# Symmetrised depthwise convolution with channel normalisation and a sign-weight feed-forward block

A Trainium2 kernel in raw Bass, and a series of changes to it. Each change is traced through the code, then its result is given.

The images are cut into sixteen tiles, each a half of an image pair, and thirty-two jobs normalise first x and then x1, the sum of x and the convolution of the normalised x. The compute engines run the same sequence of slots, mostly through `slot`, which starts each stage of a job at a fixed lag, so one slot holds stages of several neighbouring jobs. The x tiles arrive by DMA in the three slots of `STG`, are transposed by the vector engine in `bring`, and from tile 4 on land in the four-deep ring `DV`, whose reuse `slot_free` guards with `ln["lo"]`. The tensor engine forms channel sums and convolves with band matrices in three chunks, and afterwards thirty half-image tiles go through the feed-forward part in groups of six. Counting semaphores such as `xb`, `ld_x`, `ln`, `free` and `fin` order all of this.

## The inputs

The reference program's inputs, by name, type and shape:

~~~text
x: float32 [16, 192, 32, 32]
L0_conv_weight: float32 [192, 1, 7, 7]
L0_ffn_W1: float32 [768, 192]
L0_ffn_b1: float32 [768]
L0_ffn_W2: float32 [192, 768]
L0_ffn_b2: float32 [192]
~~~

## The kernel

This version passes the check below. Parts that the changes do not touch are left out, as marked.

~~~python
import concourse.bass as bass
from concourse import mybir
from contextlib import ExitStack
F32 = mybir.dt.float32
F16 = mybir.dt.float16
ALU = mybir.AluOpType
ACT = mybir.ActivationFunctionType
AX = mybir.AxisListType
RMAX = bass.bass_isa.ReduceOp.max
P = 128
B, C, H, W = 16, 192, 32, 32
PIX = H * W
HID = 4 * C
KS, PAD = 7, 3
GROUPS = 5
C1 = C - P
PAIRS = B // 2
CHUNKS = (2, 3, 3)
FIRST = (0, CHUNKS[0], CHUNKS[0] + CHUNKS[1])
QW = 32
HALF = PIX // 2
QTR = HALF // 2
HROWS = H // 2
TILES = B
JOBS = 2 * TILES
TW = 3 * HALF
NST = 3 * HROWS
DEV = 4
CUN = 4
UNITS = 32 // CUN
SLOT0 = (2 * CHUNKS[0] + 3, 2 * (CHUNKS[0] + CHUNKS[1]) + 3, TILES + 2 * CHUNKS[0])
SLOTF = TILES + 2 * (CHUNKS[0] + CHUNKS[1])
WITH = tuple(z - a for a, z in zip(SLOT0, SLOT0[1:] + (SLOTF,)))
PW = 3 * PIX
XSC, WSC = 16.0, 256.0
QB, QEPS = 128.0, 1e-5
CLIP = 127.99999237060547
HSC = 256.0
MT = HID // P
MH = MT // 2
RP1 = HID // GROUPS // 3
RP2 = C // GROUPS
FT = (B // GROUPS * GROUPS) * 2
GT = FT // GROUPS
LAST = FT - GT
OW = HALF + QTR
YR, Y2R = 8, 8
LAGA = GT
LAG2 = LAGA + 1
LAGE = LAG2 + 1
LAGF = LAGE + GT
LEAD = 2
RW = 64
PREP = 3 + 2 + MT
KP = 2 * KS
def build(nc, x, cw, w1, b1, w2, b2, out):
    ctx = ExitStack()
    with ctx:
        arena = ctx.enter_context(nc.sbuf_tensor("arena", [P, 51712], F32))
        def view(at, words, dt=F32):
            v = arena[:, at:at + words]
            return v if dt == F32 else v.bitcast(dt)
        def sb(name, shape, dt=F32):
            return ctx.enter_context(nc.sbuf_tensor(name, shape, dt))
        def sem(name):
            return ctx.enter_context(nc.semaphore(name))
        ker_d = nc.dram_tensor("ker_d", (C // 2, RW, 2 * KP), F16).ap()
        band_d = nc.dram_tensor("band_d", (C // 2, QW, QW * 2 * KP), F16).ap()
        wt_d = nc.dram_tensor("wt_d", (P, 2 * HID + MT * C), F16).ap()
        x1_d = nc.dram_tensor("x1_d", (B, C, PIX), F32).ap()
        tn_d = nc.dram_tensor("tn_d", (B, C, PIX), F32).ap()
# ... lines 72 to 78 left out
        def split_pairs(at, pairs):
            return [view(at + e * pairs * PW // 2, pairs * PW // 2, F16)
                    .rearrange("p (k s h i) -> p k s h i", k=pairs, s=3, h=H) for e in range(2)]
        XC = [view(a, k * PW).rearrange("p (k s n) -> p k s n", k=k, s=3)
              for a, k in zip((R0, R1, R2), CHUNKS)]
        XN = [split_pairs(a, k) for a, k in zip((R1, R2, R3), CHUNKS)]
        BD = view(A2, A3 - A2, F16).rearrange("p (g r c j k) -> p g r c j k", g=2, r=2, c=P, j=2)
        STG = view(A3, 3 * TW).rearrange("p (r s n) -> p r s n", r=3, s=3)
        DV = view(0, DEV * TW).rearrange("p (r s n) -> p r s n", r=DEV, s=3)
# ... lines 88 to 100 left out
        WTN = 2 * HID + MT * C
        at = A2
        def weights(v):
            return (v[:, 0:HID], v[:, HID:2 * HID], v[:, 2 * HID:WTN].rearrange("p (m c) -> p m c", m=MT))
        wtb = view(R3, WTN // 2, F16)
        W1P, W1Q, W2P = weights(wtb)
        TAW = view(at, 2 * HALF).rearrange("p (r n) -> p r n", r=2)
        TA = view(at, 2 * HALF, F16).rearrange("p (r n) -> p r n", r=2)
        at += 2 * HALF
        TB = view(at, 2 * (HALF + 1), F16).rearrange("p (r n) -> p r n", r=2)
        at += 2 * (HALF + 1) + 2
        HI = view(at, MT * HALF, F16).rearrange("p (r m n) -> p r m n", r=2, m=MT)
        at += MT * HALF
        WT = view(at, WTN // 2, F16)
# ... lines 115 to 117 left out
        Y = view(R0, YR * MT * HALF).rearrange("p (r m n) -> p r m n", r=YR, m=MT)
        assert R0 + YR * MT * HALF == R2
        Y2 = view(R2, Y2R * OW).rearrange("p (r n) -> p r n", r=Y2R)
        XO = view(R2 + Y2R * OW, 2 * OW).rearrange("p (r n) -> p r n", r=2)
        assert (Y2R + 2) * OW <= A2 - R2
        assert LAST % YR == 0 and GT == YR - 2 and GT * OW <= 2 * MT * HALF
        SPARE = view(R0 + GT * MT * HALF, GT * OW).rearrange("p (r n) -> p r n", r=GT)
# ... lines 125 to 133 left out
        MU = sb("MU", [P, 2, NST])
        SD = sb("SD", [P, 2, NST])
        RS = sb("RS", [P, 2, NST])
# ... lines 137 to 141 left out
        bank = [ctx.enter_context(nc.psum_tensor(f"bank{i}", [P, 512], F32)) for i in range(5)]
        sqp = ctx.enter_context(nc.psum_tensor("sqp", [P, TW], F32))
# ... lines 144 to 178 left out
        block = ctx.enter_context(nc.Block())
        def xslab(t, dram):
            k, cols = t // 2, slice((t % 2) * HALF, (t % 2 + 1) * HALF)
            return (dram[2 * k:2 * k + 2, 0:P, cols].rearrange("b c n -> c b n"),
                    dram[2 * k, P:C, cols], dram[2 * k + 1, P:C, cols])
        def load_x(eng, t, slot):
            a, lo, hi = xslab(t, x)
            eng.dma_start(STG[:, slot, 0:2, :], a).then_inc(ld_x[slot], 16)
            eng.dma_start(STG[0:C1, slot, 2, :], lo).then_inc(ld_x[slot], 16)
            eng.dma_start(STG[C1:P, slot, 2, :], hi).then_inc(ld_x[slot], 16)
        def store_tile(eng, t, dst, slot, done):
            a, lo, hi = xslab(t, dst)
            eng.dma_start(a, STG[:, slot, 0:2, :]).then_inc(done, 16)
            eng.dma_start(lo, STG[0:C1, slot, 2, :]).then_inc(done, 16)
            eng.dma_start(hi, STG[C1:P, slot, 2, :]).then_inc(done, 16)
        def chunk_of(t):
            c = max(c for c in range(3) if t // 2 >= FIRST[c])
            return c, t // 2 - FIRST[c]
        def xtile(t):
            c, k = chunk_of(t)
            return XC[c][:, k, :, (t % 2) * HALF:(t % 2 + 1) * HALF]
        def dev(n):
            return DV[:, n % DEV]
        def source(n):
            return dev(n) if 2 * CHUNKS[0] <= n < TILES else xtile(n % TILES)
        def brings(n):
            return n >= TILES + 2 * CHUNKS[0]
        def brought(n):
            return n + 1 if n < TILES else n + 1 - 2 * CHUNKS[0]
        def slot_free(eng, n):
            if n >= DEV:
                eng.wait_ge(ln["lo"], n - DEV + 1)
        def slot(n, stages, channel=None, after=()):
            for i, (stage, lag) in enumerate(stages):
                if 0 <= n - lag < JOBS:
                    stage(n - lag)
                for j in range(CUN):
                    if channel and after[j] == i:
                        channel(j)
        def part(n, e):
            if n < TILES:
                (c, k), h0 = chunk_of(n), (n % 2) * HROWS
                return XN[c][e][:, k, :, h0:h0 + HROWS, :]
            return xtile(n - TILES).bitcast(F16).rearrange("p s (h i e) -> p s h i e", i=QW, e=2)[:, :, :, :, e]
        def rows(v):
            return v.rearrange("p s (h i) -> p s h i", i=QW)
        def per_row(v, par):
            return v[:, par, :].rearrange("p (s h) -> p s h", s=3).unsqueeze(3).to_broadcast([P, 3, HROWS, QW])
        def channel(v, i):
            return v[:, :, :, :, i:i + 1] if isinstance(i, int) else v[:, :, :, :, bass.ds(i, 1)]
        def conv_words(g, chunk, i):
            ns, pairs = 2 - g, CHUNKS[chunk]
            at = 2 * g * pairs * H
            v = XC[chunk][:, :, 2 * g:2 * g + ns, :].rearrange("p k s (h i) -> p k s h i", i=QW)
            return channel(v, i).rearrange("p k s h o -> p k (s h o)"), \
                cps[i % CUN][:, at:at + pairs * ns * H].rearrange("p (k n) -> p k n", k=pairs)
        def low_half(u):
            return Y[:, u % YR, :, :].bitcast(F16).rearrange("p m (n e) -> p m n e", e=2)[:, :, :, 0]
        def low_parts(u):
            if u < LAST:
                return (slice(0, MH), slice(MH, MT)), None
            return (slice(0, 2), slice(2, 4)), slice(4, MT)
        def result(u):
            if u < LAST:
                return XO[:, u % 2, :]
            return SPARE[:, u - LAST, :]
        def halves(dram, b, cols):
            return [dram[b, P:C, cols.start + e * QTR:cols.start + (e + 1) * QTR] for e in range(2)]
        def next_x(eng, n):
            if brings(n + 1) and n + 1 < JOBS:
                eng.wait_ge(xb, brought(n))
                load_x(eng, n + 1 - TILES, 2)
        def results(eng, n):
            if TILES <= n < JOBS:
                eng.wait_ge(xt, n - TILES + 1)
                store_tile(eng, n - TILES, x1_d, 0, st_x1)
            if TILES <= n - 4 < JOBS:
                eng.wait_ge(tt, n - TILES - 3)
                store_tile(eng, n - TILES - 4, tn_d, 1, st_tn)
        @block.sync
        def _(sp):
            sp.dma_start(kraw, cw.rearrange("(p s) o a b -> p (s o) a b", s=2)).then_inc(ld_k, 16)
            for t in range(3):
                load_x(sp, t, t)
            sp.wait_ge(ker_step, 12)
            sp.dma_start(ker_d, kpad.rearrange("p t s k -> p t (s k)")).then_inc(st_ker, 16)
            for g in range(GROUPS):
                sp.dma_start(w1f[0:RP1, g, :], w1[g * 3 * RP1:(g + 1) * 3 * RP1, :]
                             .rearrange("(p r) c -> p (r c)", r=3)).then_inc(ld_w, 16)
                sp.dma_start(w2f[0:RP2, g, :], w2[g * RP2:(g + 1) * RP2, :]).then_inc(ld_w, 16)
            sp.wait_ge(st_ker, 16)
            for n in range(4):
                m0, mn, step = n * (C // 8), C // 8, 2 * KP
                src = bass.AP(ker_d.tensor, (m0 * RW + QW - 1) * step, [[RW * step, mn], [-step, QW], [1, QW * step]])
                sp.dma_start(band_d[m0:m0 + mn, :, :], src).then_inc(st_band, 16)
            sp.dma_start(b1s[:, :], b1.rearrange("(m p) -> p m", p=P), allow_slow_non_contiguous=True).then_inc(ld_b, 16)
            sp.dma_start(b2s[:, 0:1], b2[0:P].rearrange("(p o) -> p o", o=1)).then_inc(ld_b, 16)
            for e in range(2):
                sp.dma_start(b2s[e * C1:(e + 1) * C1, 1:2], b2[P:C].rearrange("(p o) -> p o", o=1)).then_inc(ld_b, 16)
            for t in range(3, SLOT0[0] + 2):
                sp.wait_ge(xb, t - 2)
                load_x(sp, t, t % 3)
            sp.wait_ge(st_band, 64)
            sp.wait_ge(zeroed, 1)
            def load_bands(pair, r, done):
                if done is not None:
                    sp.wait_ge(conv, done)
                for q in range(4):
                    quads = band_d.rearrange("(q m) w n -> q m w n", q=C // QW)[q::4 + q % 2 - q]
                    at = slice(pair, pair + 1) if isinstance(pair, int) else bass.ds(pair, 1)
                    src = quads[0:2, at, :, :].rearrange("g o w n -> w (g o) n")
                    dst = BD[q * QW:(q + 1) * QW, :, r, q * QW:(q + 1) * QW, :, :].rearrange("p g c j k -> p g (c j k)")
                    sp.dma_start(dst, src).then_inc(ld_band[r], 16)
            for r in range(2):
                load_bands(r, r, None)
            for chunk in range(3):
                with sp.Fori(1 if chunk == 0 else 0, UNITS) as m:
                    for r in range(2):
                        load_bands(2 * m + r, r, 4 * m + 2 * r - 2 + 32 * chunk)
            def load_tokens(s):
                b, half, cols = s // 2, s % 2, slice((s % 2) * HALF, (s % 2 + 1) * HALF)
                sp.wait_ge(st_tn, 48 * (b // 2 * 2 + half + 1))
                if s >= 2:
                    sp.wait_ge(mm1, MT * (s - 1))
                sp.dma_start(TAW[:, s % 2, :], tn_d[b, 0:P, cols]).then_inc(ld_ta[s % 2], 16)
                src = tn_d[b, P:C, cols].bitcast(F16)
                sp.dma_start(TB[0:C1, s % 2, 1:1 + 2 * HALF], src).then_inc(ld_ta[s % 2], 16)
                sp.dma_start(TB[C1:P, s % 2, 0:2 * HALF], src).then_inc(ld_ta[s % 2], 16)
            def load_x1(u):
                b, half, cols = u // 2, u % 2, slice((u % 2) * HALF, (u % 2 + 1) * HALF)
                here = ld_xo[u % 2] if u < LAST else ld_xl
                sp.wait_ge(st_x1, 48 * (b // 2 * 2 + half + 1))
                if 2 <= u < LAST:
                    sp.wait_ge(st_o[u % 2], 48 * (u // 2))
                sp.dma_start(result(u)[:, 0:HALF], x1_d[b, 0:P, cols]).then_inc(here, 16)
                for e, src in enumerate(halves(x1_d, b, cols)):
                    sp.dma_start(result(u)[e * C1:(e + 1) * C1, HALF:OW], src).then_inc(here, 16)
            def store(u):
                b, cols = u // 2, slice((u % 2) * HALF, (u % 2 + 1) * HALF)
                sp.wait_ge(fin, u + 1)
                sp.dma_start(out[b, 0:P, cols], result(u)[:, 0:HALF]).then_inc(st_o[u % 2], 16)
                for e, dst in enumerate(halves(out, b, cols)):
                    sp.dma_start(dst, result(u)[e * C1:(e + 1) * C1, HALF:OW]).then_inc(st_o[u % 2], 16)
            sp.wait_ge(conv, 3 * QW)
            sp.wait_ge(st_wt, 16)
            sp.dma_start(WT, wt_d[:, :]).then_inc(ld_wt, 16)
            for s in range(-LEAD, FT + LAGF + 1):
                n = SLOTF + LEAD + s
                next_x(sp, n)
                results(sp, n)
                if 0 <= s + 2 < FT:
                    load_tokens(s + 2)
                if 0 <= s - LAGF - 1 < FT:
                    store(s - LAGF - 1)
                if s == LAST + LAG2 + 1:
                    sp.wait_ge(mm2[1], LAST)
                    for u in range(LAST, FT):
                        load_x1(u)
                if 0 <= s - LAGF + 1 < LAST:
                    if s - LAGF + 1 == 0:
                        sp.wait_ge(tt, TILES)
                    load_x1(s - LAGF + 1)
                if s == LAGF:
                    sp.wait_ge(st_x1, 48 * TILES)
                    sp.dma_start(out[B - 1, :, :], x1_d[B - 1, :, :]).then_inc(st_tail, 16)
            sp.wait_ge(st_tail, 16)
            for e in range(2):
                sp.wait_ge(st_o[e], 48 * (FT // 2))
            sp.wait_ge(st_tn, 48 * TILES)
        @block.gpsimd
        def _(pool):
            pool.memset(ident[:, :], 0.0).then_inc(consts, 1)
            pool.memset(sumlo[:, :], 0.0).then_inc(consts, 1)
            pool.memset(sumhi[:, :], 0.0).then_inc(consts, 1)
            pool.memset(sumall[:, :], 0.0).then_inc(consts, 1)
            pool.memset(ones, 1.0).then_inc(consts, 1)
            pool.memset(eps[:, 0:1], 1e-6 / (XSC * XSC)).then_inc(consts, 1)
            pool.memset(eps[:, 1:2], 1e-5 / (XSC * XSC)).then_inc(consts, 1)
            n = 7
            pool.wait_ge(consts, n)
            pool.affine_select(out=ident[:, :], in_=ident[:, :], compare_op=ALU.not_equal, fill=1.0, base=0,
                               pattern=[[-1, P]], channel_multiplier=1).then_inc(consts, 1)
            n += 1
            for q in range(4):
                for m in (sumall, sumlo if q < 2 else sumhi):
                    v = m[:, :].rearrange("p (a b) -> p a b", b=QW)
                    pool.affine_select(out=v, in_=v, compare_op=ALU.not_equal, fill=1.0, base=-q * QW,
                                       pattern=[[0, 4], [-1, QW]], channel_multiplier=1).then_inc(consts, 1)
                    n += 1
                    pool.wait_ge(consts, n)
            pool.memset(view(A2, A3 - A2), 0.0).then_inc(zeroed, 1)
            def centre(n):
                pool.wait_ge(ln["mu"], n + 1)
                slot_free(pool, n)
                pool.tensor_tensor(out=rows(dev(n)), in0=rows(source(n)), in1=per_row(MU, n % 2),
                                   op=ALU.subtract).then_inc(ln["d"], 1)
            def scale(n):
                pool.wait_ge(ln["r"], n + 1)
                v = rows(dev(n))
                pool.tensor_tensor(out=v, in0=v, in1=per_row(RS, n % 2), op=ALU.mult).then_inc(ln["xn"], 1)
            def low(n):
                if n >= TILES:
                    pool.wait_ge(ln["hi"], n + 1)
                    pool.tensor_tensor(out=part(n, 1), in0=rows(dev(n)), in1=part(n, 0),
                                       op=ALU.subtract).then_inc(ln["lo"], 1)
            stages = ((low, 3), (scale, 2), (centre, 0))
            for n in range(SLOTF):
                slot(n, stages)
            for s in range(-LEAD, FT + LAGF):
                slot(SLOTF + LEAD + s, stages)
                if 1 <= s <= FT and s % GT == 0:
                    g = s // GT - 1
                    pool.wait_ge(gmx, g + 1)
                    pool.partition_all_reduce(gm[:, 1:2], gm[:, 0:1], P, RMAX).then_inc(gall, 1)
                u = s - LAGA
                if 0 <= u < FT:
                    for e, ms in enumerate(low_parts(u)[0]):
                        pool.wait_ge(hi2, 2 * u + 1 + (ms.stop > MH))
                        pool.tensor_tensor(out=low_half(u)[:, ms, :], in0=Y[:, u % YR, ms, :],
                                           in1=HI[:, u % 2, ms, :], op=ALU.subtract).then_inc(lo2, 1)
                u = s - LAGE
                if 0 <= u < FT and u % GT == GT - 1:
                    pool.wait_ge(gmx2, u // GT + 1)
                    pool.partition_all_reduce(gm[:, 5:6], gm[:, 4:5], P, RMAX).then_inc(gall2, 1)
        @block.scalar
        def _(act):
            def stat(dst, src, func, bias=None, **kw):
                def go(o, i, lo, hi):
                    b = {} if bias is None else {"bias": bias[lo:hi, :]}
                    return act.activation(o, i, func, **b, **kw)
                go(dst[:, 0:2 * HROWS], src[:, 0:2 * HROWS], 0, P)
                go(dst[0:C1, 2 * HROWS:NST], src[0:C1, 0:HROWS], 0, C1)
                return go(dst[C1:P, 2 * HROWS:NST], src[C1:P, HROWS:2 * HROWS], C1, P)
            def mean(n):
                act.wait_ge(ln["mps"], n + 1)
                stat(MU[:, n % 2, :], stp[:, (n % 2) * 32:(n % 2) * 32 + 32], ACT.Copy, scale=1.0 / C) \
                    .then_inc(ln["mu"], 1)
            def deviation(n):
                act.wait_ge(ln["vps"], n + 1)
                p = n // TILES
                stat(SD[:, n % 2, :], stp[:, 64 + (n % 2) * 32:96 + (n % 2) * 32], ACT.Sqrt,
                     bias=eps[:, p:p + 1], scale=1.0 / (C * XSC * XSC)).then_inc(ln["sd"], 1)
            def square(n):
                act.wait_ge(ln["d"], n + 1)
                if n >= 1:
                    act.wait_ge(ln["s2"], n)
                act.activation(sqp[:, :].rearrange("p (s n) -> p s n", s=3), dev(n), ACT.Square) \
                    .then_inc(ln["sq"], 1)
            def high(n):
                act.wait_ge(ln["xn"], n + 1)
                if n == 2 * CHUNKS[0]:
                    act.wait_ge(prep_done, PREP)
                if n == 2 * (CHUNKS[0] + CHUNKS[1]):
                    act.wait_ge(st_wt, 16)
                if n >= TILES:
                    act.wait_ge(xt, n - TILES + 1)
                act.activation(part(n, 0), rows(dev(n)), ACT.Copy).then_inc(ln["hi"], 1)
            stages = ((deviation, 2), (high, 3), (square, 1), (mean, 0))
            def signs(g):
                act.activation(w1s[0:RP1, g, :, :], w1f[0:RP1, g, :].rearrange("p (r c) -> p r c", r=3), ACT.Sign,
                               bias=wmean[0:RP1, g:g + 1], scale=1.0).then_inc(prep_sign, 1)
                act.activation(w2s[0:RP2, g, :, :], w2f[0:RP2, g, :].rearrange("p (m f) -> p m f", m=MT), ACT.Sign,
                               bias=wmean[0:RP2, GROUPS + g:GROUPS + g + 1], scale=1.0).then_inc(prep_sign, 1)
            for n in range(SLOT0[0]):
                slot(n, stages)
                if n == 3:
                    act.wait_ge(prep_mean, 2)
                if 3 <= n < 6:
                    for g in range(2 * n - 6, min(2 * n - 4, GROUPS)):
                        signs(g)
            act.wait_ge(prep_done, PREP)
            act.dma_start(wt_d[:, :], wtb).then_inc(st_wt, 16)
            def fetch(n):
                if n + 2 < TILES:
                    act.wait_ge(xb, n)
                    load_x(act, n + 2, (n + 2) % 3)
                next_x(act, n)
            def keep(n):
                results(act, n)
            def evac(chunk, i):
                act.wait_ge(conv, QW * chunk + i + 1)
                for g in range(2):
                    dst, src = conv_words(g, chunk, i)
                    act.activation(dst, src, ACT.Copy, scale=1.0 / (XSC * WSC)).then_inc(free[i % CUN], 1)
            stages = ((deviation, 2), (high, 3), (square, 1), (fetch, 0), (mean, 0), (keep, 0))
            for n in range(SLOT0[0], SLOT0[1]):
                slot(n, stages)
            for chunk in (1, 2):
                for m in range(UNITS):
                    if m < WITH[chunk]:
                        slot(SLOT0[chunk] + m, stages, lambda j: evac(chunk, CUN * m + j), (0, 2, 4, 5))
# ... lines 470 to 472 left out
            def hidden(s):
                for m in range(MT):
                    c = s * MT + m
                    act.wait_ge(mm1, c + 1)
                    if m == 0 and s == 0:
                        act.wait_ge(tt, 2 * CHUNKS[0])
                    if m == 0 and s == CHUNKS[0]:
                        act.wait_ge(tt, SLOTF - TILES)
                    if m == 0 and s >= YR:
                        act.wait_ge(mm2[1], s - YR + 1)
                    act.activation(Y[:, s % YR, m, :], m1p[c % 4][:, :], ACT.Identity, bias=b1s[:, m:m + 1],
                                   scale=1.0).then_inc(ev1, 1)
            def gelus(u):
                act.wait_ge(gsc, u // GT + 1)
                act.activation(Y[:, u % YR, :, :], Y[:, u % YR, :, :], ACT.Gelu, scale=gm[:, 3:4]).then_inc(gelu, 1)
            def highs(u):
                for e in range(2):
                    ms = slice(e * MH, (e + 1) * MH)
                    act.wait_ge(hs, 2 * u + e + 1)
                    if u >= 2:
                        act.wait_ge(mm2[1], u - 1)
                    act.activation(HI[:, u % 2, ms, :], Y[:, u % YR, ms, :], ACT.Copy).then_inc(hi2, 1)
# ... lines 495 to 509 left out
        def _(dve):
# ... lines 511 to 514 left out
            def rot(s, k):
                w = kraw[:, s, :, :]
                if k == 1:
                    return w[:, :, rev].rearrange("p a b -> p b a")
                if k == 2:
                    return w[:, rev, rev]
                return w[:, rev, :].rearrange("p a b -> p b a")
            n = 1
            for k in (1, 2, 3):
                for s in range(2):
                    v.tensor_tensor(out=kacc[:, s, :, :], in0=(kraw if k == 1 else kacc)[:, s, :, :], in1=rot(s, k),
                                    op=ALU.add).then_inc(ker_step, 1)
                n += 2
                dve.wait_ge(ker_step, n)
# ... lines 529 to 534 left out
            for src, high, low in ends:
                v.tensor_copy(high, src).then_inc(ker_step, 1)
            dve.wait_ge(ker_step, 10)
            for src, high, low in ends:
                v.tensor_tensor(out=low, in0=src, in1=high, op=ALU.subtract).then_inc(ker_step, 1)
            def weight_sums():
                dve.wait_ge(ld_w, 160)
                v.memset(wsum[:, :], 0.0).then_inc(bias_step, 1)
                dve.wait_ge(bias_step, 1)
                v.reduce_sum(wsum[0:RP1, 0:GROUPS], w1f[0:RP1, :, :], axis=AX.X).then_inc(prep_sum, 1)
                v.reduce_sum(wsum[0:RP2, GROUPS:], w2f[0:RP2, :, :], axis=AX.X).then_inc(prep_sum, 1)
            def weight_means():
                dve.wait_ge(prep_tot, 1)
                v.tensor_scalar(wmean[:, 0:GROUPS], bank[0][:, 0:GROUPS], -1.0 / (3 * RP1 * C), None, ALU.mult) \
                    .then_inc(prep_mean, 1)
                v.tensor_scalar(wmean[:, GROUPS:], bank[0][:, GROUPS:2 * GROUPS], -1.0 / (RP2 * HID), None, ALU.mult) \
                    .then_inc(prep_mean, 1)
                dve.wait_ge(ld_b, 64)
                v.tensor_scalar(b1s[:, :], b1s[:, :], XSC, None, ALU.mult).then_inc(bias_step, 1)
                v.tensor_scalar(b2s[:, :], b2s[:, :], HSC, None, ALU.mult).then_inc(bias_step, 1)
                dve.wait_ge(bias_step, 3)
            def weight_copies():
                dve.wait_ge(prep_t, 1)
                v.memset(W1P[:, GROUPS * 3 * RP1:], 0.0).then_inc(prep_done, 1)
                v.memset(W1Q[:, GROUPS * 3 * RP1:], 0.0).then_inc(prep_done, 1)
                v.memset(W2P[:, :, GROUPS * RP2:], 0.0).then_inc(prep_done, 1)
                for dst, src in ((W1P, t1a), (W1Q, t1b)):
                    o = dst[:, 0:GROUPS * 3 * RP1].rearrange("p (g q r) -> p g r q", g=GROUPS, r=3)
                    i = src.rearrange("p (g r q) -> p g r q", g=GROUPS, r=3)[:, :, :, 0:RP1]
                    v.tensor_copy(o, i).then_inc(prep_done, 1)
                dve.wait_ge(prep_t, 2)
                for m in range(MT):
                    v.tensor_copy(W2P[:, m, 0:GROUPS * RP2].rearrange("p (g q) -> p g q", g=GROUPS),
                                  t2[m]).then_inc(prep_done, 1)
            def bring(n):
                if n < TILES:
                    dve.wait_ge(ld_x[n % 3], 48 * (n // 3 + 1))
                    if n >= 2 * CHUNKS[0]:
                        slot_free(dve, n)
                    v.transpose(source(n), STG[:, n % 3, :, :]).then_inc(xb, 1)
                    dve.wait_ge(xb, n + 1)
                elif brings(n):
                    added = n - TILES - 2 * CHUNKS[0] + 1
                    dve.wait_ge(ld_x[2], 48 * (TILES // 3 + added))
                    slot_free(dve, n)
                    v.transpose(dev(n), STG[:, 2, :, :]).then_inc(xb, 1)
                    dve.wait_ge(xb, brought(n))
                    if n in SLOT0 or n == SLOTF:
                        for f in free:
                            dve.wait_ge(f, 2 * UNITS * (chunk_of(n - TILES)[0] + 1))
                    x1 = xtile(n - TILES)
                    v.tensor_tensor(out=x1, in0=x1, in1=dev(n), op=ALU.add).then_inc(xadd, 1)
                    dve.wait_ge(xadd, added)
            def red1(n):
                if n == TILES:
                    for f in free:
                        dve.wait_ge(f, 2 * UNITS)
                v.reduce_sum(S1[:, n % 2, :].rearrange("p (s h) -> p s h", s=3), rows(source(n)), axis=AX.X) \
                    .then_inc(ln["s1"], 1)
                if n >= TILES:
                    if n > TILES:
                        dve.wait_ge(st_x1, 48 * (n - TILES))
                    v.transpose(STG[:, 0, :, :], xtile(n - TILES)).then_inc(xt, 1)
            def red2(n):
                dve.wait_ge(ln["sq"], n + 1)
                v.reduce_sum(S2[:, n % 2, :], sqp[:, :].rearrange("p (a i) -> p a i", i=QW), axis=AX.X) \
                    .then_inc(ln["s2"], 1)
            def recip(n):
                dve.wait_ge(ln["sd"], n + 1)
                v.reciprocal(RS[:, n % 2, :], SD[:, n % 2, :]).then_inc(ln["r"], 1)
            def low(n):
                if n < TILES:
                    dve.wait_ge(ln["hi"], n + 1)
                    v.tensor_tensor(out=part(n, 1), in0=rows(dev(n)), in1=part(n, 0),
                                    op=ALU.subtract).then_inc(ln["lo"], 1)
            def back(n):
                if n >= TILES:
                    dve.wait_ge(ln["lo"], n + 1)
                    if n > TILES:
                        dve.wait_ge(st_tn, 48 * (n - TILES))
                    v.transpose(STG[:, 1, :, :], xtile(n - TILES)).then_inc(tt, 1)
            stages = ((bring, 0), (red1, 0), (back, 4), (low, 3), (recip, 2), (red2, 1))
            def add_conv(i):
                dve.wait_ge(conv, i + 1)
                for g in range(2):
                    xs, ps = conv_words(g, 0, i)
                    v.scalar_tensor_tensor(out=xs, in0=ps, scalar=1.0 / (XSC * WSC), in1=xs, op0=ALU.mult,
                                           op1=ALU.add).then_inc(free[i % CUN], 1)
            for n in range(SLOT0[0]):
                slot(n, stages)
                if n == 1:
                    weight_sums()
                if n == 2:
                    weight_means()
            weight_copies()
            for m in range(UNITS):
                if m < WITH[0]:
                    slot(SLOT0[0] + m, stages, lambda j: add_conv(CUN * m + j), (0, 1, 3, 4))
                else:
                    for j in range(CUN):
                        add_conv(CUN * m + j)
            for n in range(SLOT0[1], SLOTF):
                slot(n, stages)
            def vector_low(u):
                ms = low_parts(u)[1]
                dve.wait_ge(hi2, 2 * u + 2)
                v.tensor_tensor(out=low_half(u)[:, ms, :], in0=Y[:, u % YR, ms, :], in1=HI[:, u % 2, ms, :],
                                op=ALU.subtract).then_inc(lo2v, 1)
            for s in range(-LEAD, FT + LAGF):
                slot(SLOTF + LEAD + s, stages)
                if 1 <= s <= FT:
                    u = s - 1
                    dve.wait_ge(ev1, MT * (u + 1))
                    v.tensor_reduce(am[:, u % GT:u % GT + 1], Y[:, u % YR, :, :], AX.XY, ALU.max,
                                    apply_absolute_value=True).then_inc(amx, 1)
                    if u % GT == GT - 1:
# ... lines 651 to 653 left out
                        dve.wait_ge(gall, g)
                        v.tensor_scalar(gm[:, 2:3], gm[:, 1:2], 1.0 / XSC, QEPS, ALU.mult, ALU.add).then_inc(gsc_t, 1)
                        dve.wait_ge(gsc_t, 2 * g - 1)
                        v.reciprocal(gm[:, 2:3], gm[:, 2:3]).then_inc(gsc_t, 1)
# ... lines 658 to 678 left out
                if 0 <= u < FT:
# ... lines 680 to 682 left out
                    if u < LAST:
                        dve.wait_ge(ld_xo[u % 2], 48 * (u // 2 + 1))
                    else:
                        dve.wait_ge(ld_xl, 48 * GT)
                    dve.wait_ge(clipd, u + 1)
                    v.scalar_tensor_tensor(out=result(u), in0=Y2[:, u % Y2R, :], scalar=-CLIP,
                                           in1=result(u), op0=ALU.max, op1=ALU.add).then_inc(fin, 1)
                u = s - LAGE
                if 0 <= u < FT:
                    if u == 0:
                        dve.wait_ge(tt, TILES)
                    if u >= Y2R:
                        dve.wait_ge(fin, u - Y2R + 1)
                    for e, cols in ((0, slice(0, HALF)), (1, slice(HALF, OW))):
                        dve.wait_ge(mm2[e], u + 1)
                        v.tensor_scalar(Y2[:, u % Y2R, cols], m2p[e][u % 2][:, 0:cols.stop - cols.start],
                                        b2s[:, e:e + 1], None, ALU.add).then_inc(ev2, 1)
                    dve.wait_ge(ev2, 2 * (u + 1))
                    v.tensor_reduce(am2[:, u % GT:u % GT + 1], Y2[:, u % Y2R, :], AX.X, ALU.max,
# ... lines 702 to 708 left out
        def _(pe):
            t = nc.tensor
            def channel_sums(out0, s):
                for img, edge in ((0, sumlo), (1, sumhi)):
                    o = stp[:, out0 + img * HROWS:out0 + (img + 1) * HROWS]
                    t.matmul(o, sumall[:, :], s[:, img * HROWS:(img + 1) * HROWS], start=True, stop=False)
                    last = t.matmul(o, edge[:, :], s[:, 2 * HROWS:NST], start=False, stop=True)
                return last
            def sums1(n, par):
                pe.wait_ge(ln["s1"], n + 1)
                channel_sums(par * 32, S1[:, par, :]).then_inc(ln["mps"], 1)
            def sums2(n, par):
                pe.wait_ge(ln["s2"], n + 1)
                channel_sums(64 + par * 32, S2[:, par, :]).then_inc(ln["vps"], 1)
            def stage2(n):
                if n + 1 < JOBS:
                    pe.wait_ge(ln["mu"], n + 2)
                else:
                    pe.wait_ge(ln["sd"], n)
                sums2(n, n % 2)
            def stage1(n):
                if n >= 2:
                    pe.wait_ge(ln["sd"], n - 1)
                elif n == 1:
                    pe.wait_ge(ln["mu"], 1)
                sums1(n, n % 2)
            stages = ((stage2, 2), (stage1, 0))
            def conv_channel(chunk, m, j4, first):
                j, r, i, pairs = j4 % 2, j4 // 2, CUN * m + j4, CHUNKS[chunk]
                if not first:
                    pe.wait_ge(free[j4], 2 * m + 2 * UNITS * chunk)
                pe.wait_ge(ld_band[r], 64 * m + 64 * (UNITS * chunk + 1))
                for g in range(2):
                    ns, at = 2 - g, 2 * g * pairs * H
# ... lines 743 to 754 left out
            def unit(chunk, m, parity=None, first=False):
                for j4 in range(CUN):
                    conv_channel(chunk, m, j4, first)
                    if parity is None:
                        continue
                    if j4 == 0:
                        pe.wait_ge(ln["mu"], m + SLOT0[chunk])
                        sums2(m + (SLOT0[chunk] - 2), parity)
                    if j4 == 1:
                        pe.wait_ge(ln["sd"], m + (SLOT0[chunk] - 1))
                        sums1(m + SLOT0[chunk], parity)
            pe.wait_ge(consts, 16)
# ... lines 767 to 784 left out
            for chunk in range(3):
                pe.wait_ge(ln["lo"], 2 * (FIRST[chunk] + CHUNKS[chunk]))
                par, have, m0 = SLOT0[chunk] % 2, WITH[chunk], 0
                if chunk == 0:
# ... lines 789 to 797 left out
            for f in free:
                pe.wait_ge(f, 3 * 2 * UNITS)
            for s in range(-LEAD, FT + LAG2):
                slot(SLOTF + LEAD + s, stages)
# ... lines 802 to 817 left out
                if 0 <= u < FT:
                    if u == 0:
                        pe.wait_ge(ln["sd"], JOBS)
                    if u >= 2:
                        pe.wait_ge(ev2, 2 * (u - 1))
                    ours, vectors = low_parts(u)
                    for m in range(MT):
# ... lines 825 to 827 left out
                        if vectors and m == vectors.start:
                            pe.wait_ge(lo2v, u - LAST + 1)
                        for n, src in enumerate((HI[:, u % 2, m, :], low_half(u)[:, m, :])):
                            last = t.matmul(m2p[0][u % 2], W2T[:, m, 0:P], src, start=(m == n == 0),
# ... lines 832 to 840 left out
def kernel(x, L0_conv_weight, L0_ffn_W1, L0_ffn_b1, L0_ffn_W2, L0_ffn_b2):
# ... lines 842 to 846 left out
    for name, a in (("x", np.asarray(x).reshape(B, C, PIX)), ("cw", L0_conv_weight), ("w1", L0_ffn_W1),
# ... lines 848 to 850 left out
        args.append(nc.dram_tensor(name, a.shape, mybir.dt.from_np(a.dtype), kind="ExternalInput").ap())
    out = nc.dram_tensor("out", (B, C, PIX), F32, kind="ExternalOutput").ap()
# ... lines 853 to 856 left out
~~~

## The check

Each version is built for the chip and then run in the instruction-level simulator with its race detector on. The run must end, and the outputs must be finite and agree with the reference within bounds. A version can fail by a data race (a PSUM bank conflict among them), a semaphore race, a deadlock, NaN or inf, wrong values, a read of memory that it has not written, or a refusal by the build. The simulator fills memory that was never written with NaN and refuses most reads of bytes that still belong to an earlier tile.

## Change 1, to the kernel above

~~~diff
--- before.py
+++ after.py
@@ -205,6 +205,8 @@
             return n >= TILES + 2 * CHUNKS[0]
         def brought(n):
             return n + 1 if n < TILES else n + 1 - 2 * CHUNKS[0]
+        def added(n):
+            return n - TILES - 2 * CHUNKS[0] + 1
         def slot_free(eng, n):
             if n >= DEV:
                 eng.wait_ge(ln["lo"], n - DEV + 1)
@@ -245,9 +247,9 @@
         def halves(dram, b, cols):
             return [dram[b, P:C, cols.start + e * QTR:cols.start + (e + 1) * QTR] for e in range(2)]
         def next_x(eng, n):
-            if brings(n + 1) and n + 1 < JOBS:
-                eng.wait_ge(xb, brought(n))
-                load_x(eng, n + 1 - TILES, 2)
+            if brings(n + 2) and n + 2 < JOBS:
+                eng.wait_ge(xb, brought(n + 1))
+                load_x(eng, n + 2 - TILES, 2)
         def results(eng, n):
             if TILES <= n < JOBS:
                 eng.wait_ge(xt, n - TILES + 1)
@@ -275,7 +277,7 @@
             sp.dma_start(b2s[:, 0:1], b2[0:P].rearrange("(p o) -> p o", o=1)).then_inc(ld_b, 16)
             for e in range(2):
                 sp.dma_start(b2s[e * C1:(e + 1) * C1, 1:2], b2[P:C].rearrange("(p o) -> p o", o=1)).then_inc(ld_b, 16)
-            for t in range(3, SLOT0[0] + 2):
+            for t in range(3, SLOT0[0] + 3):
                 sp.wait_ge(xb, t - 2)
                 load_x(sp, t, t % 3)
             sp.wait_ge(st_band, 64)
@@ -381,7 +383,15 @@
                     pool.wait_ge(ln["hi"], n + 1)
                     pool.tensor_tensor(out=part(n, 1), in0=rows(dev(n)), in1=part(n, 0),
                                        op=ALU.subtract).then_inc(ln["lo"], 1)
-            stages = ((low, 3), (scale, 2), (centre, 0))
+            def add(n):
+                if brings(n):
+                    pool.wait_ge(xb, brought(n))
+                    if n in SLOT0 or n == SLOTF:
+                        for f in free:
+                            pool.wait_ge(f, 2 * UNITS * (chunk_of(n - TILES)[0] + 1))
+                    x1 = xtile(n - TILES)
+                    pool.tensor_tensor(out=x1, in0=x1, in1=dev(n), op=ALU.add).then_inc(xadd, 1)
+            stages = ((low, 3), (centre, 0), (scale, 2), (add, -1))
             for n in range(SLOTF):
                 slot(n, stages)
             for s in range(-LEAD, FT + LAGF):
@@ -449,9 +459,9 @@
             act.wait_ge(prep_done, PREP)
             act.dma_start(wt_d[:, :], wtb).then_inc(st_wt, 16)
             def fetch(n):
-                if n + 2 < TILES:
-                    act.wait_ge(xb, n)
-                    load_x(act, n + 2, (n + 2) % 3)
+                if n + 3 < TILES:
+                    act.wait_ge(xb, n + 1)
+                    load_x(act, n + 3, n % 3)
                 next_x(act, n)
             def keep(n):
                 results(act, n)
@@ -572,21 +582,16 @@
                     if n >= 2 * CHUNKS[0]:
                         slot_free(dve, n)
                     v.transpose(source(n), STG[:, n % 3, :, :]).then_inc(xb, 1)
+                elif brings(n):
+                    dve.wait_ge(ld_x[2], 48 * (TILES // 3 + added(n)))
+                    slot_free(dve, n)
+                    v.transpose(dev(n), STG[:, 2, :, :]).then_inc(xb, 1)
+            def red1(n):
+                if n < TILES:
                     dve.wait_ge(xb, n + 1)
                 elif brings(n):
-                    added = n - TILES - 2 * CHUNKS[0] + 1
-                    dve.wait_ge(ld_x[2], 48 * (TILES // 3 + added))
-                    slot_free(dve, n)
-                    v.transpose(dev(n), STG[:, 2, :, :]).then_inc(xb, 1)
-                    dve.wait_ge(xb, brought(n))
-                    if n in SLOT0 or n == SLOTF:
-                        for f in free:
-                            dve.wait_ge(f, 2 * UNITS * (chunk_of(n - TILES)[0] + 1))
-                    x1 = xtile(n - TILES)
-                    v.tensor_tensor(out=x1, in0=x1, in1=dev(n), op=ALU.add).then_inc(xadd, 1)
-                    dve.wait_ge(xadd, added)
-            def red1(n):
-                if n == TILES:
+                    dve.wait_ge(xadd, added(n))
+                elif n == TILES:
                     for f in free:
                         dve.wait_ge(f, 2 * UNITS)
                 v.reduce_sum(S1[:, n % 2, :].rearrange("p (s h) -> p s h", s=3), rows(source(n)), axis=AX.X) \
@@ -613,13 +618,14 @@
                     if n > TILES:
                         dve.wait_ge(st_tn, 48 * (n - TILES))
                     v.transpose(STG[:, 1, :, :], xtile(n - TILES)).then_inc(tt, 1)
-            stages = ((bring, 0), (red1, 0), (back, 4), (low, 3), (recip, 2), (red2, 1))
+            stages = ((red1, 0), (bring, -1), (back, 4), (low, 3), (recip, 2), (red2, 1))
             def add_conv(i):
                 dve.wait_ge(conv, i + 1)
                 for g in range(2):
                     xs, ps = conv_words(g, 0, i)
                     v.scalar_tensor_tensor(out=xs, in0=ps, scalar=1.0 / (XSC * WSC), in1=xs, op0=ALU.mult,
                                            op1=ALU.add).then_inc(free[i % CUN], 1)
+            bring(0)
             for n in range(SLOT0[0]):
                 slot(n, stages)
                 if n == 1:
@@ -627,12 +633,17 @@
                 if n == 2:
                     weight_means()
             weight_copies()
+            def add_lagging(c):
+                if 0 <= c - 2:
+                    add_conv(c - 2)
             for m in range(UNITS):
                 if m < WITH[0]:
-                    slot(SLOT0[0] + m, stages, lambda j: add_conv(CUN * m + j), (0, 1, 3, 4))
+                    slot(SLOT0[0] + m, stages, lambda j: add_lagging(CUN * m + j), (0, 1, 3, 4))
                 else:
                     for j in range(CUN):
-                        add_conv(CUN * m + j)
+                        add_lagging(CUN * m + j)
+            for i in range(QW - 2, QW):
+                add_conv(i)
             for n in range(SLOT0[1], SLOTF):
                 slot(n, stages)
             def vector_low(u):
~~~

The change moves the x1 add from the vector engine to `add` on GpSimd, issues `bring` and the x loads a slot earlier, and delays `add_conv` by two channels. Two things are to be checked: whether every `ln["lo"]` count that `slot_free` awaits in `bring` can be reached before that wait, and whether `fetch` and the sync loop load each x tile exactly once.

The vector engine's list is `stages = ((red1, 0), (bring, -1), (back, 4), (low, 3), (recip, 2), (red2, 1))`, so slot n runs `red1(n)`, then `bring(n+1)`, and later `low(n-3)`. From tile 4 on, `bring` calls `slot_free`, which awaits `ln["lo"]` >= n - DEV + 1. In slot 3, `bring(4)` therefore awaits a count of 1. That increment belongs to `low(0)`, which the same engine issues in the same slot, two stages behind. GpSimd's `low` adds only for n >= 16, and those jobs need `red1(16)` from the vector engine.

The Trainium skill's PSUM page calls the VectorE queue strict FIFO, so the wait stands in front of its only supplier: the count is 0, 1 is wanted, and `low(0)` is never reached. `red2(2)` and `recip(1)` lie behind it too, which starves the tensor and scalar engines.

The sync engine loads tiles 0 to 2 and, by `range(3, SLOT0[0] + 3)`, 3 to 9. `fetch` starts in slot 7 and loads 10 to 15. Each tile is loaded once, so the circle is the vector engine's alone.

Verdict: it deadlocks.

Result: the version deadlocked.

~~~text
DeadlockException: Deadlock detected!
simulate(): machine quiescent with 31 timeline(s) still parked — deadlock:
  core 0 I-100: parked on SemWait { wait: SyncWait { sync_type: semaphore, id: 136, ant_name: Some("xb"), wait_mode: sem_ge_imm, wait_value: Some(5), wait_reg: None }, receive_overhead_ns: 0 }
  core 0 I-1245: parked on SemWait { wait: SyncWait { sync_type: semaphore, id: 130, ant_name: Some("ln_vps"), wait_mode: sem_ge_imm, wait_value: Some(3), wait_reg: None }, receive_overhead_ns: 8 }
  core 0 I-1246: parked on DeviceAcquire { device: Engine { engine: Activation, component: WAIT_STAGE }, role: OTHER, parts: DeviceParts { mask: 65535, mode: 0 } }
  core 0 I-1247: parked on DeviceAcquire { device: Engine { engine: Activation, component: WAIT_STAGE }, role: OTHER, parts: DeviceParts { mask: 65535, mode: 0 } }
[cut]
~~~

## Change 2, to the kernel above

~~~diff
--- before.py
+++ after.py
@@ -205,6 +205,8 @@
             return n >= TILES + 2 * CHUNKS[0]
         def brought(n):
             return n + 1 if n < TILES else n + 1 - 2 * CHUNKS[0]
+        def added(n):
+            return n - TILES - 2 * CHUNKS[0] + 1
         def slot_free(eng, n):
             if n >= DEV:
                 eng.wait_ge(ln["lo"], n - DEV + 1)
@@ -275,7 +277,7 @@
             sp.dma_start(b2s[:, 0:1], b2[0:P].rearrange("(p o) -> p o", o=1)).then_inc(ld_b, 16)
             for e in range(2):
                 sp.dma_start(b2s[e * C1:(e + 1) * C1, 1:2], b2[P:C].rearrange("(p o) -> p o", o=1)).then_inc(ld_b, 16)
-            for t in range(3, SLOT0[0] + 2):
+            for t in range(3, SLOT0[0] + 3):
                 sp.wait_ge(xb, t - 2)
                 load_x(sp, t, t % 3)
             sp.wait_ge(st_band, 64)
@@ -449,9 +451,9 @@
             act.wait_ge(prep_done, PREP)
             act.dma_start(wt_d[:, :], wtb).then_inc(st_wt, 16)
             def fetch(n):
-                if n + 2 < TILES:
-                    act.wait_ge(xb, n)
-                    load_x(act, n + 2, (n + 2) % 3)
+                if n + 3 < TILES:
+                    act.wait_ge(xb, n + 1)
+                    load_x(act, n + 3, n % 3)
                 next_x(act, n)
             def keep(n):
                 results(act, n)
~~~

The change makes the sync engine load one more x tile before the bands, has `fetch` load tile `n + 3` after a later `xb` count, and defines a helper `added`. Two things are to be checked: whether the sync loop and `fetch` together load each x tile exactly once, and whether each awaited `xb` count guarantees that the `STG` slot being refilled has been read.

`SLOT0[0]` is 7, so the sync engine loads tiles 0 to 2 and then, by `range(3, SLOT0[0] + 3)`, tiles 3 to 9. On the scalar engine `fetch` enters the stage list at slot 7: `fetch(7)` loads tile 10, and `n + 3 < TILES` makes `fetch(12)` with tile 15 the last. That is 3 + 7 + 6 = 16 tiles, each once, so 48 increments a tile make `48 * (n // 3 + 1)` name tile n. The helper `added` arrives without a caller; `bring` assigns its own local of that name.

`bring(n)` raises `xb` and then awaits n + 1, so that count means tiles 0 to n have been read from `STG`. Sync refills the slot of tile t - 3 after `xb` >= t - 2, and `fetch` refills the slot of tile n after `xb` >= n + 1; both are exact.

The later count can be reached as well. `bring(n)` awaits `ln["lo"]` >= n - 3, given by `low(n-4)` in vector slot n - 1, which follows `high(n-4)` in scalar slot n - 1, ahead of `fetch(n)`. Behind `fetch(n)`, `mean(n)` needs `red1(n)` and so `bring(n)` in any case. The sync engine's last wait in its loop, `xb` >= 7, needs `bring(6)` in vector slot 6, before the first `add_conv`.

Verdict: it passes the check.

Result: the version passed the check.

## Change 3, to the kernel above

~~~diff
--- before.py
+++ after.py
@@ -205,6 +205,8 @@
             return n >= TILES + 2 * CHUNKS[0]
         def brought(n):
             return n + 1 if n < TILES else n + 1 - 2 * CHUNKS[0]
+        def added(n):
+            return n - TILES - 2 * CHUNKS[0] + 1
         def slot_free(eng, n):
             if n >= DEV:
                 eng.wait_ge(ln["lo"], n - DEV + 1)
@@ -245,9 +247,9 @@
         def halves(dram, b, cols):
             return [dram[b, P:C, cols.start + e * QTR:cols.start + (e + 1) * QTR] for e in range(2)]
         def next_x(eng, n):
-            if brings(n + 1) and n + 1 < JOBS:
-                eng.wait_ge(xb, brought(n))
-                load_x(eng, n + 1 - TILES, 2)
+            if brings(n + 2) and n + 2 < JOBS:
+                eng.wait_ge(xb, brought(n + 1))
+                load_x(eng, n + 2 - TILES, 2)
         def results(eng, n):
             if TILES <= n < JOBS:
                 eng.wait_ge(xt, n - TILES + 1)
@@ -275,7 +277,7 @@
             sp.dma_start(b2s[:, 0:1], b2[0:P].rearrange("(p o) -> p o", o=1)).then_inc(ld_b, 16)
             for e in range(2):
                 sp.dma_start(b2s[e * C1:(e + 1) * C1, 1:2], b2[P:C].rearrange("(p o) -> p o", o=1)).then_inc(ld_b, 16)
-            for t in range(3, SLOT0[0] + 2):
+            for t in range(3, SLOT0[0] + 3):
                 sp.wait_ge(xb, t - 2)
                 load_x(sp, t, t % 3)
             sp.wait_ge(st_band, 64)
@@ -381,7 +383,15 @@
                     pool.wait_ge(ln["hi"], n + 1)
                     pool.tensor_tensor(out=part(n, 1), in0=rows(dev(n)), in1=part(n, 0),
                                        op=ALU.subtract).then_inc(ln["lo"], 1)
-            stages = ((low, 3), (scale, 2), (centre, 0))
+            def add(n):
+                if brings(n):
+                    pool.wait_ge(xb, brought(n))
+                    if n in SLOT0 or n == SLOTF:
+                        for f in free:
+                            pool.wait_ge(f, 2 * UNITS * (chunk_of(n - TILES)[0] + 1))
+                    x1 = xtile(n - TILES)
+                    pool.tensor_tensor(out=x1, in0=x1, in1=dev(n), op=ALU.add).then_inc(xadd, 1)
+            stages = ((low, 3), (centre, 0), (scale, 2), (add, -1))
             for n in range(SLOTF):
                 slot(n, stages)
             for s in range(-LEAD, FT + LAGF):
@@ -572,21 +582,16 @@
                     if n >= 2 * CHUNKS[0]:
                         slot_free(dve, n)
                     v.transpose(source(n), STG[:, n % 3, :, :]).then_inc(xb, 1)
+                elif brings(n):
+                    dve.wait_ge(ld_x[2], 48 * (TILES // 3 + added(n)))
+                    slot_free(dve, n)
+                    v.transpose(dev(n), STG[:, 2, :, :]).then_inc(xb, 1)
+            def red1(n):
+                if n < TILES:
                     dve.wait_ge(xb, n + 1)
                 elif brings(n):
-                    added = n - TILES - 2 * CHUNKS[0] + 1
-                    dve.wait_ge(ld_x[2], 48 * (TILES // 3 + added))
-                    slot_free(dve, n)
-                    v.transpose(dev(n), STG[:, 2, :, :]).then_inc(xb, 1)
-                    dve.wait_ge(xb, brought(n))
-                    if n in SLOT0 or n == SLOTF:
-                        for f in free:
-                            dve.wait_ge(f, 2 * UNITS * (chunk_of(n - TILES)[0] + 1))
-                    x1 = xtile(n - TILES)
-                    v.tensor_tensor(out=x1, in0=x1, in1=dev(n), op=ALU.add).then_inc(xadd, 1)
-                    dve.wait_ge(xadd, added)
-            def red1(n):
-                if n == TILES:
+                    dve.wait_ge(xadd, added(n))
+                elif n == TILES:
                     for f in free:
                         dve.wait_ge(f, 2 * UNITS)
                 v.reduce_sum(S1[:, n % 2, :].rearrange("p (s h) -> p s h", s=3), rows(source(n)), axis=AX.X) \
@@ -613,13 +618,14 @@
                     if n > TILES:
                         dve.wait_ge(st_tn, 48 * (n - TILES))
                     v.transpose(STG[:, 1, :, :], xtile(n - TILES)).then_inc(tt, 1)
-            stages = ((bring, 0), (red1, 0), (back, 4), (low, 3), (recip, 2), (red2, 1))
+            stages = ((red1, 0), (back, 4), (low, 3), (bring, -1), (recip, 2), (red2, 1))
             def add_conv(i):
                 dve.wait_ge(conv, i + 1)
                 for g in range(2):
                     xs, ps = conv_words(g, 0, i)
                     v.scalar_tensor_tensor(out=xs, in0=ps, scalar=1.0 / (XSC * WSC), in1=xs, op0=ALU.mult,
                                            op1=ALU.add).then_inc(free[i % CUN], 1)
+            bring(0)
             for n in range(SLOT0[0]):
                 slot(n, stages)
                 if n == 1:
@@ -627,12 +633,17 @@
                 if n == 2:
                     weight_means()
             weight_copies()
+            def add_lagging(c):
+                if 0 <= c - 2:
+                    add_conv(c - 2)
             for m in range(UNITS):
                 if m < WITH[0]:
-                    slot(SLOT0[0] + m, stages, lambda j: add_conv(CUN * m + j), (0, 1, 3, 4))
+                    slot(SLOT0[0] + m, stages, lambda j: add_lagging(CUN * m + j), (0, 2, 3, 4))
                 else:
                     for j in range(CUN):
-                        add_conv(CUN * m + j)
+                        add_lagging(CUN * m + j)
+            for i in range(QW - 2, QW):
+                add_conv(i)
             for n in range(SLOT0[1], SLOTF):
                 slot(n, stages)
             def vector_low(u):
~~~

The change moves the x1 add to `add` on GpSimd, issues `bring` one slot ahead after `low`, lengthens the sync load loop, advances `next_x`, and delays `add_conv`. Two things are to be checked: whether `bring`, `add` and `slot_free` wait only for work that can finish first, and whether the sync loop and `fetch` load each tile once, so that `ld_x` counts identify tiles.

In vector slot n, `low(n-3)` raises `ln["lo"]` to n - 2 before `bring(n+1)` awaits that count. From slot 19 on, GpSimd's `low`, first in its list, supplies it. `add(n+1)`, last in GpSimd's slot n, awaits the transpose of `bring(n+1)`, and `red1(n+1)` awaits that add one slot later. These waits run one way, so the first place holds.

The sync loop is now `range(3, SLOT0[0] + 3)`, tiles 3 to 9, while `fetch` keeps `load_x(act, n + 2, (n + 2) % 3)` and starts in slot 7, again with tile 9. Both loads go ahead at `xb` >= 7, into slot 0, each adding 48 to `ld_x[0]`. Tiles 0, 3 and 6 give 144, and `bring(9)` awaits 192. Half of the 96 arriving increments suffice. The transpose can thus read slot 0 while the scalar queue's load is still writing it.

A second fault follows: `bring(12)` awaits 240, which tile 9's two loads already reach. It comes three tiles later.

Verdict: it fails with a data race.

Result: the version failed with a data race.

~~~text
RaceCondition: Single-core race (core 0)
READ(arena) without proper synchronization with prior op WRITE(arena) that updates ld_x0 to 208, but this READ only waited on ld_x0 >= 192. The prior op is SDMA packets on HWDGE queue of Activation (qActDynamicHW) engines 0,1,2,3,4,5,6,7,8,9,10,11,12,13,14,15 (#1 on engine 0).
Prior Instruction I-1302 : ACT DMACopy wait:S[xb]>=7 out=[dt.float32@arena_set+47104:[[51712, 128], [512, 2], [1, 512]]] in=[dt.float32@x_set+1573376:[[1024, 128], [196608, 2], [1, 512]]] queue=qActDynamicHW mode=Copy oob_is_err=True cce_op=AluOpType.bypass single_packet=False ant_dge_precooked=True  update:S[ld_x0]+=16
Current Instruction I-2725 : DVE StreamTranspose wait:S[ln_lo]>=6 out=[dt.float32@arena_set+1536:[[51712, 128], [1, 1536]]] in=[dt.float32@arena_set+47104:[[51712, 128], [1, 1536]]]  update:S[xb]++1
~~~

## Change 4, to the kernel above

~~~diff
--- before.py
+++ after.py
@@ -306,19 +306,23 @@
                 sp.dma_start(TB[C1:P, s % 2, 0:2 * HALF], src).then_inc(ld_ta[s % 2], 16)
             def load_x1(u):
                 b, half, cols = u // 2, u % 2, slice((u % 2) * HALF, (u % 2 + 1) * HALF)
-                here = ld_xo[u % 2] if u < LAST else ld_xl
                 sp.wait_ge(st_x1, 48 * (b // 2 * 2 + half + 1))
-                if 2 <= u < LAST:
+                if u >= 2:
                     sp.wait_ge(st_o[u % 2], 48 * (u // 2))
-                sp.dma_start(result(u)[:, 0:HALF], x1_d[b, 0:P, cols]).then_inc(here, 16)
+                sp.dma_start(result(u)[:, 0:HALF], x1_d[b, 0:P, cols]).then_inc(ld_xo[u % 2], 16)
                 for e, src in enumerate(halves(x1_d, b, cols)):
-                    sp.dma_start(result(u)[e * C1:(e + 1) * C1, HALF:OW], src).then_inc(here, 16)
+                    sp.dma_start(result(u)[e * C1:(e + 1) * C1, HALF:OW], src).then_inc(ld_xo[u % 2], 16)
             def store(u):
                 b, cols = u // 2, slice((u % 2) * HALF, (u % 2 + 1) * HALF)
                 sp.wait_ge(fin, u + 1)
                 sp.dma_start(out[b, 0:P, cols], result(u)[:, 0:HALF]).then_inc(st_o[u % 2], 16)
                 for e, dst in enumerate(halves(out, b, cols)):
                     sp.dma_start(dst, result(u)[e * C1:(e + 1) * C1, HALF:OW]).then_inc(st_o[u % 2], 16)
+            def image(u, dram):
+                two, b = SPARE[:, u - LAST:u - LAST + 2, :], u // 2
+                upper = dram[b, P:C, :].rearrange("c (t e n) -> c t e n", t=2, e=2)
+                return [(two[:, :, 0:HALF], dram[b, 0:P, :].rearrange("c (t n) -> c t n", t=2))] + \
+                    [(two[e * C1:(e + 1) * C1, :, HALF:OW], upper[:, :, e, :]) for e in range(2)]
             sp.wait_ge(conv, 3 * QW)
             sp.wait_ge(st_wt, 16)
             sp.dma_start(WT, wt_d[:, :]).then_inc(ld_wt, 16)
@@ -328,12 +332,18 @@
                 results(sp, n)
                 if 0 <= s + 2 < FT:
                     load_tokens(s + 2)
-                if 0 <= s - LAGF - 1 < FT:
-                    store(s - LAGF - 1)
+                u = s - LAGF - 1
+                if 0 <= u < LAST:
+                    store(u)
+                if LAST <= u < FT and u % 2:
+                    sp.wait_ge(fin, u + 1)
+                    for here, dst in image(u - 1, out):
+                        sp.dma_start(dst, here).then_inc(st_tail, 16)
                 if s == LAST + LAG2 + 1:
                     sp.wait_ge(mm2[1], LAST)
-                    for u in range(LAST, FT):
-                        load_x1(u)
+                    for u in range(LAST, FT, 2):
+                        for here, src in image(u, x1_d):
+                            sp.dma_start(here, src).then_inc(ld_xl, 16)
                 if 0 <= s - LAGF + 1 < LAST:
                     if s - LAGF + 1 == 0:
                         sp.wait_ge(tt, TILES)
~~~

The change loads and stores the last group's `SPARE` tiles as whole images through `image`, signalling stores on `st_tail`, and keeps `load_x1` and `store` for earlier tiles. Two things are to be checked: whether the `ld_xl` count that the vector engine awaits equals what the image loads deliver, and whether the closing `st_tail` and `st_o` waits can be reached and cover every store.

`image` returns three pieces, and `for u in range(LAST, FT, 2):` visits u = 24, 26 and 28. Nine DMAs add 16 each, so `ld_xl` ends at 144, and `load_x1` now adds to `ld_xo` only. The vector engine still executes `dve.wait_ge(ld_xl, 48 * GT)` for u >= LAST, and GT = 6 makes that 288. At u = 24 it stops with `fin` at 24. The sync engine, at its u = 25, awaits `fin` >= u + 1 = 26 before storing the first image, and only the stopped engine raises `fin`. All increments of `ld_xl` are spent, so neither engine moves again.

At the close, `st_tail` receives 16 from the copy of `out[B - 1, :, :]` and would receive 144 from image stores, yet the wait is for 16: reachable, but it does not cover those nine stores. `store` runs for u < 24, twelve per parity, giving `st_o` 12 × 48 = 576 against an awaited `48 * (FT // 2)` = 720. That is a second endless wait, but it stands after the loop in which the sync engine has already stopped.

Verdict: it deadlocks.

Result: the version deadlocked.

~~~text
DeadlockException: Deadlock detected!
simulate(): machine quiescent with 5 timeline(s) still parked — deadlock:
  The program has branches, so an instruction said to be still to come may never run.
  Core 0: DVE is stuck at I-3681 (EventSemaphore, just before kernel.py:698): ld_xl (Sem149) is 144 and must be >= 288. Everything found on this core that adds to it has run; SP I-704 (DMACopy, kernel.py:346) is the last in program order.
  Core 0: SP is stuck at I-755 (DMACopy, kernel.py:341): fin (Sem174) is 24 and must be >= 26. DVE I-3682 (TensorScalarPtr, kernel.py:698) would add 1, but comes 1 instruction after I-3681, where DVE is stuck; 5 more instructions would add to it.
[cut]
~~~

## Change 5, on top of change 2

~~~diff
--- before.py
+++ after.py
@@ -247,9 +247,9 @@
         def halves(dram, b, cols):
             return [dram[b, P:C, cols.start + e * QTR:cols.start + (e + 1) * QTR] for e in range(2)]
         def next_x(eng, n):
-            if brings(n + 1) and n + 1 < JOBS:
-                eng.wait_ge(xb, brought(n))
-                load_x(eng, n + 1 - TILES, 2)
+            if brings(n + 2) and n + 2 < JOBS:
+                eng.wait_ge(xb, brought(n + 1))
+                load_x(eng, n + 2 - TILES, 2)
         def results(eng, n):
             if TILES <= n < JOBS:
                 eng.wait_ge(xt, n - TILES + 1)
@@ -383,7 +383,15 @@
                     pool.wait_ge(ln["hi"], n + 1)
                     pool.tensor_tensor(out=part(n, 1), in0=rows(dev(n)), in1=part(n, 0),
                                        op=ALU.subtract).then_inc(ln["lo"], 1)
-            stages = ((low, 3), (scale, 2), (centre, 0))
+            def add(n):
+                if brings(n):
+                    pool.wait_ge(xb, brought(n))
+                    if n in SLOT0 or n == SLOTF:
+                        for f in free:
+                            pool.wait_ge(f, 2 * UNITS * (chunk_of(n - TILES)[0] + 1))
+                    x1 = xtile(n - TILES)
+                    pool.tensor_tensor(out=x1, in0=x1, in1=dev(n), op=ALU.add).then_inc(xadd, 1)
+            stages = ((low, 3), (centre, 0), (scale, 2), (add, -1))
             for n in range(SLOTF):
                 slot(n, stages)
             for s in range(-LEAD, FT + LAGF):
@@ -574,21 +582,16 @@
                     if n >= 2 * CHUNKS[0]:
                         slot_free(dve, n)
                     v.transpose(source(n), STG[:, n % 3, :, :]).then_inc(xb, 1)
+                elif brings(n):
+                    dve.wait_ge(ld_x[2], 48 * (TILES // 3 + added(n)))
+                    slot_free(dve, n)
+                    v.transpose(dev(n), STG[:, 2, :, :]).then_inc(xb, 1)
+            def red1(n):
+                if n < TILES:
                     dve.wait_ge(xb, n + 1)
                 elif brings(n):
-                    added = n - TILES - 2 * CHUNKS[0] + 1
-                    dve.wait_ge(ld_x[2], 48 * (TILES // 3 + added))
-                    slot_free(dve, n)
-                    v.transpose(dev(n), STG[:, 2, :, :]).then_inc(xb, 1)
-                    dve.wait_ge(xb, brought(n))
-                    if n in SLOT0 or n == SLOTF:
-                        for f in free:
-                            dve.wait_ge(f, 2 * UNITS * (chunk_of(n - TILES)[0] + 1))
-                    x1 = xtile(n - TILES)
-                    v.tensor_tensor(out=x1, in0=x1, in1=dev(n), op=ALU.add).then_inc(xadd, 1)
-                    dve.wait_ge(xadd, added)
-            def red1(n):
-                if n == TILES:
+                    dve.wait_ge(xadd, added(n))
+                elif n == TILES:
                     for f in free:
                         dve.wait_ge(f, 2 * UNITS)
                 v.reduce_sum(S1[:, n % 2, :].rearrange("p (s h) -> p s h", s=3), rows(source(n)), axis=AX.X) \
@@ -622,6 +625,7 @@
                     xs, ps = conv_words(g, 0, i)
                     v.scalar_tensor_tensor(out=xs, in0=ps, scalar=1.0 / (XSC * WSC), in1=xs, op0=ALU.mult,
                                            op1=ALU.add).then_inc(free[i % CUN], 1)
+            bring(0)
             for n in range(SLOT0[0]):
                 slot(n, stages)
                 if n == 1:
@@ -629,12 +633,17 @@
                 if n == 2:
                     weight_means()
             weight_copies()
+            def add_lagging(c):
+                if 0 <= c - 2:
+                    add_conv(c - 2)
             for m in range(UNITS):
                 if m < WITH[0]:
-                    slot(SLOT0[0] + m, stages, lambda j: add_conv(CUN * m + j), (0, 1, 3, 4))
+                    slot(SLOT0[0] + m, stages, lambda j: add_lagging(CUN * m + j), (0, 2, 3, 4))
                 else:
                     for j in range(CUN):
-                        add_conv(CUN * m + j)
+                        add_lagging(CUN * m + j)
+            for i in range(QW - 2, QW):
+                add_conv(i)
             for n in range(SLOT0[1], SLOTF):
                 slot(n, stages)
             def vector_low(u):
~~~

The change moves the x1 add to `add` on GpSimd, advances `next_x`, calls `bring(0)` before the slot loop, moves the `xb` wait into `red1`, and delays `add_conv`. Two things are to be checked: whether `add`, `bring` and `slot_free` wait on one another without a cycle, and whether every awaited `xb` count stands for completion of the transpose that its waiter needs.

GpSimd's slot n runs `low(n-3)`, `centre(n)`, `scale(n-2)` and last `add(n+1)`, which awaits `bring(n+1)`. The vector engine issues that at the head of slot n + 1, once `slot_free` sees `ln["lo"]` >= n - 2, which `low(n-3)` gives ahead of `add(n+1)`. `red1(n+1)` then awaits that add. The chain runs one way, without a cycle.

`bring(0)` now stands before the slot loop, while the vector list still opens with `(bring, 0)`, so slot 0 calls `bring(0)` again at once. The wait on `xb` has moved into `red1`. Between the two transposes stands only the same wait for 48 on `ld_x[0]`. Both write `source(0)`, and no semaphore orders the second write after the first.

Both write equal bytes, so that pair alone need not spoil a value. The extra increment can: sync's `xb` >= 1 for tile 3 is met by the first transpose while the second may still read slot 0, and `red1(0)` is released equally early. Those faults need the first transpose finished; the second write follows directly behind it and is met first.

Verdict: it fails with a data race.

Result: the version failed with a data race.

~~~text
RaceCondition: Single-core race (core 0)
WRITE(arena) without proper synchronization with prior op WRITE(arena) which is DVE instruction #13, but this WRITE is only synchronized with DVE instructions through #10.
Prior Instruction I-2604 : DVE StreamTranspose wait:S[ld_x0]>=48 out=[dt.float32@arena_set+6144:[[51712, 128], [1024, 3], [1, 512]]] in=[dt.float32@arena_set+47104:[[51712, 128], [1, 1536]]]  update:S[xb]++1
Current Instruction I-2606 : DVE StreamTranspose wait:S[ld_x0]>=48 out=[dt.float32@arena_set+6144:[[51712, 128], [1024, 3], [1, 512]]] in=[dt.float32@arena_set+47104:[[51712, 128], [1, 1536]]]  update:S[xb]++1
~~~
